# A change to a kernel

A Trainium2 kernel in raw Bass. Each change is traced through the code before it is run; then its result is given, and at the end why.

## The inputs

The reference program's inputs, by name, type and shape:

~~~text
x: float32 [8, 64, 256]
ctx_768: float32 [8, 1601, 192]
L0_xattn_Wq: float32 [256, 1024]
L0_xattn_Wk: float32 [192, 1024]
L0_xattn_Wv: float32 [192, 1024]
L0_xattn_Wo: float32 [1024, 256]
L0_xattn_bo: float32 [256]
L0_attn_norm_w: float32 [256]
L0_attn_x_proj_w: float32 [144, 256]
L0_attn_dt_proj_w: float32 [256, 16]
L0_attn_dt_proj_b: float32 [256]
L0_attn_A_log: float32 [256, 64]
L0_attn_D: float32 [256]
L0_attn_out_proj_w: float32 [256, 256]
L0_ffn_weight: float32 [256, 256]
L0_ffn_bias: float32 [256]
~~~

## The kernel

This version passes the check below. Parts that the changes do not touch are left out, as marked.

~~~python
from contextlib import ExitStack
import concourse.bass as bass
from concourse import mybir
F32 = mybir.dt.float32
F32R = mybir.dt.float32r
ALU = mybir.AluOpType
ACT = mybir.ActivationFunctionType
AX = mybir.AxisListType
P = 128
LN_EPS = 1e-5
RMS_EPS = 1e-6
FP6_MAX = 7.5
FP6_BLOCK = 32
SCALE_FLOOR = 1e-30
ROUND = 1.5 * 2.0 ** 23
FIRST, LOOP_FROM, LOOP_TO, LAST = -1, 3, 7, 10
def perceiver_layer(nc, x, ctx, Wq, Wk, Wv, Wo, bo, norm_w, x_proj_w, dt_proj_w, dt_proj_b,
                    A_log, D, out_proj_w, ffn_w, ffn_b, out):
    NB, NQ, DM = x.shape
    NK, DC = ctx.shape[1], ctx.shape[2]
    INNER = Wq.shape[1]
    DH = 64
    TILES = INNER // P
    NT = NB * TILES
    DT = DC - P
    KT = -(-NK // P)
    KLAST = NK - (KT - 1) * P
    NKP = NK + NK % 2
    NG = -(-KT // 4)
    GROUPS = [(-(-KT * g // NG), -(-KT * (g + 1) // NG) - -(-KT * g // NG)) for g in range(NG)]
    CHUNKS = [(k * P, min(n * P, NK - k * P)) for k, n in GROUPS]
    RH, RW = DC + 2, 2 * DC + 2
    STATE = A_log.shape[1]
    RANK = dt_proj_w.shape[1]
    NS = 16
    SLICES = 2 * STATE // NS
    SG = STATE // NS
    RT = NB * NQ // P
    assert NG == len(CHUNKS) == SG == 4 and TILES == SLICES == NB == 8 and NQ == DH and DM == 2 * P
    es = ExitStack()
    with es:
        def sb(name, shape, dt=F32):
            return es.enter_context(nc.sbuf_tensor(name, shape, dt))
        def sem(name):
            return es.enter_context(nc.semaphore(name))
# ... lines 46 to 58 left out
        bias_r = sb("bias_r", [P, DM])
# ... lines 60 to 78 left out
        st = sb("st", [P, RT, 6])
        mv = sb("mv", [P, RT, 2])
        ve = sb("ve", [P, RT])
        rs0 = sb("rs0", [P, RT])
        rs1 = sb("rs1", [P, RT])
        xln = sb("xln", [P, 2, DM])
# ... lines 85 to 91 left out
        ypart = [sb(f"ypart{i}", [P, 2, SG + 1, NQ]) for i in range(2)]
        yT = sb("yT", [P, 2, NQ])
        fq = [sb(f"fq{i}", [P, DM]) for i in range(2)]
        fqT = sb("fqT", [P, 2, NQ])
        fscale = sb("fscale", [P, 2, DM // FP6_BLOCK])
# ... lines 97 to 99 left out
        bank = [es.enter_context(nc.psum_tensor(f"bank{i}", [P, 512], F32)) for i in range(8)]
# ... lines 101 to 104 left out
        bc_scratch = nc.dram_tensor("bc_scratch", [NB, P, NQ], F32, kind="Internal").ap()
        q_scratch = nc.dram_tensor("q_scratch", [NB, P, TILES, NQ], F32, kind="Internal").ap()
        def flat(t):
            return t[:] if len(t.shape) == 2 else t[:].rearrange("p a b -> p (a b)")
# ... lines 109 to 124 left out
        s_odve, s_oact = sem("open_dve"), sem("open_act")
# ... lines 126 to 136 left out
        s_t1, s_t2, s_t4, s_t5, s_t6 = (sem(n) for n in ("out_projected", "norms_transposed", "bc_projected",
                                                        "dt_projected", "y_projected"))
# ... lines 139 to 144 left out
        s_fch, s_fvar, s_fln, s_frsq = (sem(n) for n in ("ffn_dve_chain", "ffn_variance", "ffn_log", "ffn_rsqrt_guess"))
        s_fq, s_fT, s_fmm = sem("ffn_quantized"), sem("ffn_transposed"), sem("ffn_projected")
# ... lines 147 to 151 left out
        def tile_live(b, j, lag):
            return not isinstance(b, int) or 0 <= TILES * b + j - lag < NT
        def batch_live(b, lag):
            return not isinstance(b, int) or 0 <= b - lag < NB
        def misc_uses(b, j):
            return ([("q", tile_live(b, j, -1)), ("oT", tile_live(b, j, 3)), ("ctx", batch_live(b, -1)),
                     ("tail", batch_live(b, 1) and j in (2, 4, 5, 6)),
                     ("y", batch_live(b, 3) and j == 1), ("fw", isinstance(b, int) and b == 0 and j == 7),
                     ("fT", batch_live(b, 3) and j == 7), ("fmm", batch_live(b, 3) and j == 7)])
        def misc_in(b):
            return sum(bool(live) for j in range(TILES) for _, live in misc_uses(b, j))
        def misc_before(b, j, kind):
            n = 0
            if isinstance(b, int):
                n = sum(misc_in(i) for i in range(FIRST, b))
            else:
                n = (b - LOOP_FROM) * misc_in(LOOP_FROM) + sum(misc_in(i) for i in range(FIRST, LOOP_FROM))
            n += sum(bool(live) for i in range(j) for _, live in misc_uses(b, i))
            for k, live in misc_uses(b, j):
                if k == kind:
                    return n
                n += bool(live)
        def pipeline(eng, body):
            for b in range(FIRST, LOOP_FROM):
                body(b, b % 2)
            with eng.Fori(0, (LOOP_TO - LOOP_FROM) // 2) as i:
                body(2 * i + LOOP_FROM, LOOP_FROM % 2)
                body(2 * i + LOOP_FROM + 1, 1 - LOOP_FROM % 2)
            for b in range(LOOP_TO, LAST + 1):
                body(b, b % 2)
        def late(batch, s):
            return isinstance(batch, int) and SLICES * batch + s >= SLICES * (NB - 2) + 2
        def raw_loaded(batch, g):
            if g % 2 == 0:
                return 64 * batch + 32 * (g // 2 + 1)
            return 96 * batch + (32 if g == 1 else 96)
        def key_rows(kt):
            return P if kt < KT - 1 else KLAST
        def wait(eng, s, value):
            if not isinstance(value, int) or value > 0:
                eng.wait_ge(s, value)
        def settle(eng):
            eng.sem_inc(s_settled, 1)
        def half(par):
            return slice(NQ * par, NQ * par + NQ)
        def residual(b, par):
            v = x_rows[half(par)].rearrange("p r (c d) -> p (r c) d", c=2)
            if isinstance(b, int):
                return x_rows[half(par), b // 2, :]
            return v[:, bass.ds(b - par, 2), :].rearrange("p c d -> p (c d)")
        O_LN0 = 1 + 4 + 1
        TAIL_STEPS = 7
        FFN_STEPS = 24
        OPEN_ACT, OPEN_DVE = 0, 1
        OPEN_BY = [k % 2 for k in range(8 + 2 + 8 + 3)]
        OPEN_BANKS = [[bank[0], bank[1]], [bank[2], bank[3]]]
        O_WK, O_X, O_Q, O_XP, O_DTW, O_OP = 0, 8, 10, 18, 19, 20
        def open_place(k):
            who = OPEN_BY[k]
            n = sum(w == who for w in OPEN_BY[:k])
            return who, n, OPEN_BANKS[who][n % 2]
        block = es.enter_context(nc.Block())
        @block.sync
        def _(sp):
            sp.dma_start(x_rows[:], x.rearrange("(r a) q d -> (a q) r d", a=2)).then_inc(s_x, 16)
            sp.dma_start(wk_a, Wk[0:P, :]).then_inc(s_wk, 16)
            sp.dma_start(wk_b, Wk[P:DC, :]).then_inc(s_wk, 16)
            def load_raw(batch, g):
# ... lines 220 to 251 left out
            def opening(j):
                for m in {2: (0, 1), 3: (2, 3), 4: (4, 5), 5: (6, 7)}.get(j, ()):
                    who, n, _ = open_place(O_Q + m)
                    sp.wait_ge(s_oev[who], n + 1)
                    sp.dma_start(q_scratch[:, :, m, :].rearrange("b p q -> p b q"),
                                 q_stage[m % 2].rearrange("p (b q) -> p b q", b=NB)).then_inc(s_qst[m % 2], 16)
                if j == 7:
                    for i in range(2):
                        sp.wait_ge(s_qst[i], 16 * TILES // 2)
                    sp.wait_ge(s_cleared, 1)
                    sp.sem_inc(s_opened, 1)
            def load_bc(batch, g):
                if isinstance(batch, int):
                    src = bc_scratch[batch]
                else:
                    src = bc_scratch[bass.ds(batch, 1)].rearrange("o s q -> (o s) q")
                src = src.rearrange("(w g n) q -> w g (n q)", w=2, g=SG)[:, g, :]
                sp.dma_start(bcr[g % 2][:], src.partition_broadcast(P)).then_inc(s_bcr[g % 2], 16)
            def load_queries(b, par):
                nxt = 1 - par
                wait(sp, s_qp, TILES * b)
                settle(sp)
                for h in range(2):
                    if isinstance(b, int):
                        src = q_scratch[b + 1, half(h)]
                    else:
                        src = q_scratch[bass.ds(b + 1, 1), half(h)].rearrange("o p t q -> (o p) t q")
                    sp.dma_start(qd[nxt][half(h), :, half(h)], src).then_inc(s_qd[nxt], 16)
            def body(b, par):
                first = isinstance(b, int) and b == FIRST
                if isinstance(b, int) and b == 0:
                    sp.wait_ge(s_opened, 5)
                if batch_live(b, -1) and not first:
                    load_queries(b, par)
                for j in range(TILES):
                    if first:
                        opening(j)
                        if j == 7:
                            load_queries(b, par)
                    if batch_live(b, 2) and j == 0:
                        wait(sp, s_hc, SLICES * (b - 2))
                        settle(sp)
                        load_bc(b - 2, 1)
                    if batch_live(b, 2) and j in (2, 4):
                        sp.wait_ge(s_hc, SLICES * (b - 2) + j)
                        settle(sp)
                        load_bc(b - 2, j // 2 + 1)
                    if j % 2 == 1:
                        g = j // 2
                        nb, ng = (b + 1, g + 2) if g < 2 else (b + 2, g - 2)
                        if batch_live(b, -1):
                            sp.wait_ge(s_ct, 8 * (b + 1) + j + 1)
                            settle(sp)
                            sp.wait_ge(s_rowH, NG * (b + 1) + g + 1)
                            settle(sp)
                            sp.wait_ge(s_rowL, NG * (b + 1) + g + 1)
                            settle(sp)
                            if not isinstance(nb, int):
                                load_raw(nb % NB, ng)
                            elif nb < NB:
                                load_raw(nb, ng)
                    if batch_live(b, 1) and j == 6:
                        sp.wait_ge(s_misc, misc_before(b, 5, "tail") + 1)
                        settle(sp)
                        if isinstance(b, int):
                            dst = bc_scratch[b - 1]
                        else:
                            dst = bc_scratch[bass.ds(b - 1, 1)].rearrange("o s q -> (o s) q")
                        sp.dma_start(dst, bc[:]).then_inc(s_bcst, 16)
                    if batch_live(b, 1) and j == 7:
                        sp.wait_ge(s_bcst, 16 * b)
                        settle(sp)
                        wait(sp, s_hc, SLICES * (b - 1) - 2)
                        settle(sp)
                        load_bc(b - 1, 0)
                    if batch_live(b, 3) and j == 7:
                        sp.wait_ge(s_misc, misc_before(b, j, "fmm") + 1)
                        settle(sp)
                        if isinstance(b, int):
                            dst = out[b - 3]
                        else:
                            dst = out[bass.ds(b - 3, 1)].rearrange("o q d -> (o q) d")
                        sp.dma_start(dst, residual(b - 3, 1 - par)).then_inc(s_out, 16)
            pipeline(sp, body)
            sp.wait_ge(s_out, 16 * NB)
        @block.gpsimd
        def _(pool):
            pool.memset(ident[:], 0.0).then_inc(s_id0, 1)
            pool.wait_ge(s_id0, 1)
            pool.affine_select(out=ident[:], in_=ident[:], compare_op=ALU.not_equal, fill=1.0, base=0,
                               pattern=[[-1, P]], channel_multiplier=1).then_inc(s_ident, 1)
            pool.memset(one_c[:], 1.0)
            for i in range(2):
                pool.memset(qd[i][:], 0.0)
                pool.memset(rows[i][:, :, DC:DC + 1].bitcast(F32), 1.0)
                pool.memset(rows[i][:, :, DC + 1:RH].bitcast(F32), 0.0)
                pool.memset(ctH[i][:, NK:NKP].bitcast(F32), 0.0)
                pool.memset(ctL[i][:, NK:NKP].bitcast(F32), 0.0)
                pool.memset(ctT[i][:, NK:NKP].bitcast(F32), 0.0)
            pool.memset(zdt[:], 0.0).then_inc(s_cleared, 1)
            pool.wait_ge(s_cleared, 1)
            pool.sem_inc(s_opened, 1)
            def hc(batch, s):
                k = SLICES * batch + s
                g = s // 2
                pool.wait_ge(s_scan, k + 1)
                pool.tensor_tensor(hs[s % 2][:], hs[s % 2][:],
                                   bcr[g % 2][:, 1, :].rearrange("p (n q) -> p n q", n=NS), ALU.mult).then_inc(s_hc, 1)
            def prepare(batch, par, s):
                k = SLICES * batch + s
                g, h = s // 2, s % 2
                wait(pool, s_scan, k - 1)
                if not late(batch, s):
                    pool.tensor_tensor(dA[s % 2][:, :, 1:NQ],
                                   dt_[par][:, h, 1:NQ].unsqueeze(1).broadcast_to([P, NS, NQ - 1]),
                                   negA[:, h, NS * g:NS * g + NS].unsqueeze(2).broadcast_to([P, NS, NQ - 1]),
                                   ALU.mult).then_inc(s_dta, 1)
                wait(pool, s_red, k - 1)
                pool.wait_ge(s_bcr[g % 2], 16 * (2 * batch + g // 2 + 1))
                pool.tensor_tensor(hs[s % 2][:],
                                   dtx[par][:, h, :].unsqueeze(1).broadcast_to([P, NS, NQ]),
                                   bcr[g % 2][:, 0, :].rearrange("p (n q) -> p n q", n=NS), ALU.mult).then_inc(s_u, 1)
            def body(b, par):
                if isinstance(b, int) and b == 1:
                    pool.wait_ge(s_opened, 5)
                    pool.wait_ge(s_fwq, 1)
                    for i in range(2):
                        last = pool.memset(dA[i][:, :, 0:1], 0.0)
                    last.then_inc(s_dzero, 1)
                for j in range(TILES):
                    if batch_live(b, 3) and j == 0 and not late(b - 3, SLICES - 1):
                        hc(b - 3, SLICES - 1)
                    if batch_live(b, 2):
                        if j == 0:
                            pool.wait_ge(s_dt, b - 1)
                            prepare(b - 2, par, 0)
                        elif not late(b - 2, j - 1):
                            hc(b - 2, j - 1)
                        if j + 1 < SLICES:
                            prepare(b - 2, par, j + 1)
                    if batch_live(b, -1) and j % 2 == 1:
                        g = j // 2
                        k0, n = GROUPS[g]
                        nxt = 1 - par
                        pool.wait_ge(s_rowH, NG * (b + 1) + g + 1)
                        pool.tensor_tensor(rows[nxt][:, k0:k0 + n, RH:RW], raw[g % 2][:, 0:n, 0:DC],
                                           rows[nxt][:, k0:k0 + n, 0:DC].bitcast(F32),
                                           ALU.subtract).then_inc(s_rowL, 1)
            pipeline(pool, body)
        @block.scalar
        def _(act):
            step = [0]
            def link(ins, s=s_oact):
                step[0] += 1
                ins.then_inc(s, 1)
                act.wait_ge(s, step[0])
            def open_copy(k, dst, shape=None, scale=1.0):
                who, n, bk = open_place(k)
                act.wait_ge(s_ope[who], n + 1)
                act.activation(dst, shape(bk), ACT.Copy, scale=scale).then_inc(s_oev[who], 1)
            nc.scalar.preload_act_table_set("natural_log_exp_and_others")
            act.wait_ge(s_odve, 1)
            link(act.activation(rs0[:], ve[:], ACT.Ln))
            link(act.activation(rs1[:], rs0[:], ACT.Exp, scale=-0.5))
# ... lines 416 to 433 left out
            def high_of_group(t, g):
                k0, n = GROUPS[g]
                act.wait_ge(s_pt, NG * t + g + 1)
                wait(act, s_pv, NG * t + g - 1)
                act.activation(ptH[g % 2][:, 0:n, :], pt_bank[g % 2][:, 0:n * P].rearrange("p (n q) -> p n q", n=n),
                               ACT.Copy).then_inc(s_ptH, 1)
            def exp_of_chunk(t, c):
                c0, n = CHUNKS[c]
                act.wait_ge(s_nmax, t + 1)
                wait(act, s_pt, NG * (t - 1) + c + 1)
                act.activation(prob[:, c0:c0 + n], bank[c][:, 0:n], ACT.Exp, bias=nmax[:, 0:1]).then_inc(s_exp, 1)
            def decay(b, par, s):
                k = SLICES * (b - 2) + s
                if late(b - 2, s):
                    act.wait_ge(s_dt, b - 1)
                    act.wait_ge(s_scan, k - 1)
                    for n in range(NS):
                        last = act.activation(dA[s % 2][:, n, 1:NQ], dt_[par][:, s % 2, 1:NQ], ACT.Exp,
                                              scale=negA[:, s % 2, NS * (s // 2) + n:NS * (s // 2) + n + 1])
                    last.then_inc(s_dA, 1)
                else:
                    act.wait_ge(s_dta, k + 1)
                    act.activation(dA[s % 2][:, :, 1:NQ], dA[s % 2][:, :, 1:NQ], ACT.Exp).then_inc(s_dA, 1)
            def body(b, par):
                nxt = 1 - par
                B = b - 1
                if isinstance(b, int) and b == 0:
                    act.wait_ge(s_opened, 5)
                for j in range(TILES):
# ... lines 463 to 469 left out
                    if batch_live(b, 3) and j == 2:
                        h = half(nxt)
                        act.wait_ge(s_fvar, b - 2)
                        act.activation(rs0[h, 2:3], ve[h, 2:3], ACT.Ln).then_inc(s_fln, 1)
                        act.wait_ge(s_fln, b - 2)
                        act.activation(rs1[h, 2:3], rs0[h, 2:3], ACT.Exp, scale=-0.5).then_inc(s_frsq, 1)
                    if tile_live(b, j, 1):
                        exp_of_chunk(t - 1, 1)
# ... lines 478 to 495 left out
                    if batch_live(b, 1) and j == 3:
                        act.wait_ge(s_var, b)
                        act.activation(rs0[half(nxt), 0:2], ve[half(nxt), 0:2], ACT.Ln).then_inc(s_ach, 1)
                        act.wait_ge(s_ach, 2 * B + 1)
                        act.activation(rs1[half(nxt), 0:2], rs0[half(nxt), 0:2], ACT.Exp, scale=-0.5).then_inc(s_rsq, 1)
                    if batch_live(b, -1) and j % 2 == 1:
                        g = j // 2
                        k0, n = GROUPS[g]
                        act.wait_ge(s_raw[g % 2], raw_loaded(b + 1, g))
                        wait(act, s_pv, NG * TILES * b)
                        act.activation(rows[nxt][:, k0:k0 + n, 0:DC], raw[g % 2][:, 0:n, 0:DC], ACT.Copy).then_inc(s_rowH, 1)
                    if tile_live(b, j, 1):
                        high_of_group(t - 1, 2)
                    if tile_live(b, j, 3):
                        act.wait_ge(s_ao, t - 2)
                        tl = (j - 3) % TILES
                        act.activation(ao[par if j >= 3 else nxt][:, tl, :], ao_bank[:, 0:NQ], ACT.Copy).then_inc(s_aoc, 1)
                    if tile_live(b, j, 1):
                        high_of_group(t - 1, 3)
# ... lines 515 to 520 left out
                    if batch_live(b, 1) and j == 4:
                        act.wait_ge(s_t2, b)
                        for h in range(2):
                            act.activation(ypart[nxt][:, h, SG, :], misc[:, NQ * h:NQ * h + NQ], ACT.Copy, scale=D_c[:, h:h + 1])
# ... lines 525 to 527 left out
                    if batch_live(b, 1) and j == 5:
                        act.wait_ge(s_t4, b)
                        wait(act, s_bcst, 16 * B)
                        act.activation(bc[:], misc[:, 0:NQ], ACT.Copy)
                        act.activation(dlo[:], misc[0:RANK, NQ:2 * NQ], ACT.Copy).then_inc(s_misc, 1)
                    if batch_live(b, 1) and j == 6:
                        act.wait_ge(s_t5, b)
                        wait(act, s_dt, B)
                        for h in range(2):
                            last = act.activation(zdt[:, h, :], misc[:, NQ * h:NQ * h + NQ], ACT.Identity,
# ... lines 538 to 543 left out
                    if batch_live(b, 1) and j == 6:
                        act.wait_ge(s_misc, misc_before(b, j, "tail") + 1)
                        act.activation(sp1[:], zdt[:], ACT.Abs).then_inc(s_ach, 1)
                        act.wait_ge(s_ach, 2 * b)
                        act.activation(sp1[:], sp1[:], ACT.Exp, scale=-1.0).then_inc(s_sp, 1)
                        act.wait_ge(s_sp, 2 * B + 1)
                        act.activation(sp1[:], sp1[:], ACT.Ln, bias=one_c[:]).then_inc(s_sp, 1)
            pipeline(act, body)
        @block.vector
        def _(dve):
            step = [0]
            def link(ins):
                step[0] += 1
                ins.then_inc(s_odve, 1)
                dve.wait_ge(s_odve, step[0])
            def open_copy(k, dst, shape, scale=None):
                who, n, bk = open_place(k)
                dve.wait_ge(s_ope[who], n + 1)
                if scale is None:
                    dve.tensor_copy(dst, shape(bk)).then_inc(s_oev[who], 1)
                else:
                    dve.tensor_scalar(dst, shape(bk), scale, None, ALU.mult).then_inc(s_oev[who], 1)
            def newton(link, r1, r0, v):
                link(0, dve.tensor_tensor(r0, r1, r1, ALU.mult))
                link(1, dve.tensor_tensor(r0, r0, v, ALU.mult))
                link(2, dve.tensor_scalar(r0, r0, -0.5, 1.5, ALU.mult, ALU.add))
                link(3, dve.tensor_tensor(r0, r0, r1, ALU.mult))
            def mx_quantize(v, a, b, c, d, scale, inv):
                vb, ab, db = (m.rearrange("p (k e) -> p k e", e=FP6_BLOCK) for m in (v, a, d))
                shape = list(vb.shape)
                return [
                    lambda: dve.tensor_reduce(scale, vb, AX.X, ALU.max, apply_absolute_value=True),
                    lambda: dve.tensor_scalar(scale, scale, 1.0 / FP6_MAX, SCALE_FLOOR, ALU.mult, ALU.max),
                    lambda: dve.reciprocal(inv, scale),
                    lambda: dve.tensor_tensor(ab, vb, inv.unsqueeze(2).broadcast_to(shape), ALU.mult),
                    lambda: dve.tensor_tensor(b, a, a, ALU.mult),
                    lambda: dve.tensor_scalar(c, b, 16.0, None, ALU.is_ge),
                    lambda: dve.tensor_scalar(b, b, 4.0, None, ALU.is_ge),
                    lambda: dve.tensor_scalar(d, c, -2.0, 8.0, ALU.mult, ALU.add),
                    lambda: dve.scalar_tensor_tensor(d, b, -4.0, d, ALU.mult, ALU.add),
                    lambda: dve.tensor_tensor(a, a, d, ALU.mult),
                    lambda: dve.tensor_scalar(b, b, -0.125, -0.125, ALU.mult, ALU.add),
                    lambda: dve.scalar_tensor_tensor(b, c, 1.0, b, ALU.add, ALU.mult),
                    lambda: dve.tensor_scalar(d, a, ROUND, ROUND, ALU.add, ALU.subtract),
                    lambda: dve.tensor_tensor(a, d, a, ALU.subtract),
                    lambda: dve.scalar_tensor_tensor(d, a, 0.5, d, ALU.is_ge, ALU.subtract),
                    lambda: dve.tensor_tensor(d, d, b, ALU.mult),
                    lambda: dve.tensor_tensor(ab, db, scale.unsqueeze(2).broadcast_to(shape), ALU.mult),
                ]
            dve.wait_ge(s_x, 16)
            for r in range(RT):
                last = dve.bn_stats(st[:, r, :], x_rows[:, r, :])
            last.then_inc(s_dst, 1)
            dve.wait_ge(s_dst, 1)
            for r in range(RT):
                last = dve.bn_aggr(mv[:, r, :], st[:, r, :])
            last.then_inc(s_dst, 1)
            dve.wait_ge(s_dst, 2)
            link(dve.tensor_scalar(ve[:], mv[:, :, 1], LN_EPS, None, ALU.add))
            dve.wait_ge(s_oact, 2)
            newton(lambda n, ins: link(ins), rs1[:], rs0[:], ve[:])
            for r in range(RT):
                last = dve.tensor_scalar(x0[:, r, :], x_rows[:, r, :], mv[:, r, 0:1], rs0[:, r:r + 1],
                                         ALU.subtract, ALU.mult)
            link(last)
            def opening(j):
                if j == 1:
                    for m in range(1, TILES, 2):
                        open_copy(O_WK + m, wkT[:, m, :], lambda bk: bk[:, 0:2 * P])
                    open_copy(O_X + 1, xT0[:, 1, :], lambda bk: bk[:])
                if j in (2, 3, 4, 5):
                    m = 2 * (j - 2) + 1
                    if m >= 2:
                        dve.wait_ge(s_qst[m % 2], 16 * (m // 2))
                    open_copy(O_Q + m, q_stage[m % 2], lambda bk: bk[:], scale=DH ** -0.5)
                if j == 6:
                    open_copy(O_DTW, dtwT[:], lambda bk: bk[0:RANK, 0:DM])
                    dve.wait_ge(s_ws, 16 * 7)
                    link(dve.tensor_tensor(x_rows[:], x_rows[:], bo_r.unsqueeze(1).broadcast_to([P, RT, DM]), ALU.add))
                if j == 7:
                    dve.wait_ge(s_oact, 3)
                    link(dve.tensor_scalar(negA[:], negA[:], -1.0, None, ALU.mult))
                    dve.wait_ge(s_oev[OPEN_DVE], sum(w == OPEN_DVE for w in OPEN_BY))
                    dve.sem_inc(s_opened, 1)
            weight = fw_rows.rearrange("p h d -> p (h d)")
            w_tmp = [flat(hs[i])[:, 2 * DM * n:2 * DM * n + 2 * DM] for i in range(2) for n in range(2)]
            weight_ops = mx_quantize(weight, w_tmp[0], *w_tmp[1:], ypart[0][:, 0, 0, 0:2 * DM // FP6_BLOCK], ypart[0][:, 0, 1, 0:2 * DM // FP6_BLOCK])
            weight_ops.append(lambda: dve.tensor_copy(weight, w_tmp[0]))
            def low_of_group(t, g):
                k0, n = GROUPS[g]
                dve.wait_ge(s_ptH, NG * t + g + 1)
                dve.tensor_tensor(ptL[g % 2][:, 0:n, :], pt_bank[g % 2][:, 0:n * P].rearrange("p (n q) -> p n q", n=n),
                                  ptH[g % 2][:, 0:n, :].bitcast(F32), ALU.subtract).then_inc(s_ptL, 1)
            def chunk_max(t, c):
                _, n = CHUNKS[c]
                dve.wait_ge(s_scores, NG * t + c + 1)
                dve.tensor_reduce(cmax[:, c:c + 1], bank[c][:, 0:n], AX.X, ALU.max).then_inc(s_cmax, 1)
            def reduce_slice(batch, par, s):
                dve.wait_ge(s_hc, SLICES * batch + s + 1)
                dve.tensor_reduce(ypart[par][:, s % 2, s // 2, :], hs[s % 2][:].rearrange("p n q -> p q n"),
                                  AX.X, ALU.add).then_inc(s_red, 1)
            def ffn_link(b, n, ins):
                ins.then_inc(s_fch, 1)
                dve.wait_ge(s_fch, FFN_STEPS * (b - 3) + n + 1)
            def ffn_ops(par, b, j):
                h = half(par)
                r = residual(b - 3, par)
                v, mean = fq[0][h, :], mv[h, 1, 0:1]
                quant = mx_quantize(v, v, fq[1][h, :], xln[h, 0, :], xln[h, 1, :], fscale[h, 0, :], fscale[h, 1, :])
                if j == 1:
                    settle(dve)
                    ffn_link(b, 0, dve.bn_stats(st[h, 1, :], r))
                    settle(dve)
                    ffn_link(b, 1, dve.bn_aggr(mv[h, 1, :], st[h, 1, :]))
                    dve.tensor_scalar(ve[h, 2:3], mv[h, 1, 1:2], LN_EPS, None, ALU.add).then_inc(s_fvar, 1)
                if j == 2:
                    r0, r1 = rs0[h, 2:3], rs1[h, 2:3]
                    dve.wait_ge(s_frsq, b - 2)
                    newton(lambda n, ins: ffn_link(b, 2 + n, ins), r1, r0, ve[h, 2:3])
                    ffn_link(b, 6, dve.tensor_scalar(v, r, mean, r0, ALU.subtract, ALU.mult))
                if j == 3:
                    ffn_link(b, 7, dve.tensor_tensor(r, r, bias_r[h, :], ALU.add))
                for i in {3: (0, 1, 2), 4: (3, 4), 5: (5, 6, 7, 8, 9), 6: (10, 11, 12, 13, 14, 15)}.get(j, ()):
                    if i == 5:
                        dve.wait_ge(s_t2, min(b, NB) if isinstance(b, int) else b)
                    ffn_link(b, 8 + i, quant[i]())
                if j == 6:
                    quant[16]().then_inc(s_fq, 1)
            def body(b, par):
                nxt = 1 - par
                B = b - 1
                if isinstance(b, int) and b == 0:
                    dve.wait_ge(s_opened, 5)
                for j in range(TILES):
                    t = TILES * b + j
                    if isinstance(b, int) and b == FIRST:
                        opening(j)
                    if tile_live(b, j, -1):
                        i = (j + 1) % 2
                        dve.wait_ge(s_qpH, t + 2)
                        dve.tensor_tensor(qpL[i][:].rearrange("p a q -> p (a q)"), misc[:, 0:2 * P],
                                          qpH[i][:].rearrange("p a q -> p (a q)").bitcast(F32), ALU.subtract).then_inc(s_misc, 1)
                    if tile_live(b, j, 2):
                        dve.wait_ge(s_pv, NG * (t - 1))
                        dve.reciprocal(rinv[:], o_bank[:, DC:DC + 1]).then_inc(s_och, 1)
                        dve.wait_ge(s_och, 2 * (t - 2) + 1)
                        dve.tensor_scalar(olow[:], o_bank[:, RH:RW], rinv[:], None, ALU.mult).then_inc(s_och, 1)
                        dve.wait_ge(s_och, 2 * (t - 2) + 2)
                        wait(dve, s_oT, t - 3)
                        dve.scalar_tensor_tensor(osb[j % 2][:], o_bank[:, 0:DC], rinv[:], olow[:],
                                                 ALU.mult, ALU.add).then_inc(s_o, 1)
                    if tile_live(b, j, 0):
                        chunk_max(t, 0)
# ... lines 697 to 700 left out
                    if batch_live(b, 3) and j == 0:
                        if not late(b - 3, SLICES - 1):
                            reduce_slice(b - 3, nxt, SLICES - 1)
                        dve.wait_ge(s_red, SLICES * (b - 2))
                        dve.tensor_reduce(yT[:], ypart[nxt][:].rearrange("p h g q -> p h q g"), AX.X, ALU.add).then_inc(s_y, 1)
                    if batch_live(b, 2) and j >= 1 and not late(b - 2, j - 1):
                        reduce_slice(b - 2, par, j - 1)
                    if tile_live(b, j, 1):
                        low_of_group(t - 1, 1)
                    if batch_live(b, -1):
# ... lines 711 to 714 left out
                        if j % 2 == 0:
                            dve.tensor_tensor(ctL[nxt][:, k0 * P:k0 * P + w], misc[:, 0:w],
                                              ctH[nxt][:, k0 * P:k0 * P + w].bitcast(F32), ALU.subtract).then_inc(s_misc, 1)
                        else:
                            v = ctT[nxt][DT:P, k0 * P:k0 * P + w]
                            dve.tensor_tensor(v, misc[DT:P, 0:w], v.bitcast(F32), ALU.subtract).then_inc(s_misc, 1)
                    if tile_live(b, j, 0):
                        chunk_max(t, 2)
                    if tile_live(b, j, 1):
                        low_of_group(t - 1, 2)
                    if tile_live(b, j, 0):
                        chunk_max(t, 3)
                        dve.wait_ge(s_cmax, NG * (t + 1))
                        wait(dve, s_exp, NG * t)
                        dve.tensor_reduce(nmax[:, 0:1], cmax[:], AX.X, ALU.max, negate=True).then_inc(s_nmax, 1)
                    if tile_live(b, j, 1):
                        low_of_group(t - 1, 3)
                    if batch_live(b, 3) and j == 1:
                        dve.wait_ge(s_t6, b - 2)
                        r = residual(b - 3, nxt)
                        dve.tensor_tensor(r, misc[half(nxt), 0:DM], r, ALU.add).then_inc(s_misc, 1)
                        dve.wait_ge(s_misc, misc_before(b, j, "y") + 1)
                    if batch_live(b, 3):
                        ffn_ops(nxt, b, j)
                    if batch_live(b, 3) and j == 7:
                        dve.wait_ge(s_fmm, b - 2)
                        r = residual(b - 3, nxt)
                        dve.tensor_tensor(r, misc[half(nxt), 0:DM], r, ALU.add).then_inc(s_misc, 1)
                    if isinstance(b, int) and b == 0:
                        for ins in weight_ops[3 * j:3 * j + 3]:
# ... lines 745 to 747 left out
                    if batch_live(b, 1) and j == 2:
                        h = half(nxt)
                        r = residual(B, nxt)
                        dve.wait_ge(s_t1, b)
                        dve.tensor_tensor(r, misc[h, 0:DM], r, ALU.add).then_inc(s_misc, 1)
                        dve.wait_ge(s_misc, misc_before(b, j, "tail") + 1)
                        k = TAIL_STEPS * B
                        settle(dve)
                        dve.bn_stats(st[h, 0, :], r).then_inc(s_tch, 1)
                        dve.wait_ge(s_tch, k + 1)
                        settle(dve)
                        dve.bn_aggr(mv[h, 0, :], st[h, 0, :]).then_inc(s_tch, 1)
                        dve.wait_ge(s_tch, k + 2)
                        dve.tensor_scalar(ve[h, 0:1], mv[h, 0, 1:2], LN_EPS, None, ALU.add)
                        dve.tensor_scalar(ve[h, 1:2], mv[h, 0, 1:2], 1.0 + RMS_EPS, RMS_EPS * LN_EPS,
                                          ALU.mult, ALU.add).then_inc(s_var, 1)
                    if batch_live(b, 2):
                        s = j
# ... lines 766 to 769 left out
                        dve.tensor_tensor_scan(out=hflat, data0=dA[s % 2][:].rearrange("p n q -> p (n q)"), data1=hflat,
                                               initial=0.0, op0=ALU.mult, op1=ALU.add).then_inc(s_scan, 1)
                        if late(b - 2, s):
                            dve.wait_ge(s_scan, k + 1)
# ... lines 774 to 778 left out
                    if batch_live(b, 1) and j == 3:
# ... lines 780 to 782 left out
                        dve.wait_ge(s_rsq, b)
                        dve.tensor_tensor(rs0[h, 0:2], rs1[h, 0:2], rs1[h, 0:2], ALU.mult).then_inc(s_tch, 1)
                        dve.wait_ge(s_tch, k + 1)
                        dve.tensor_tensor(rs0[h, 0:2], rs0[h, 0:2], ve[h, 0:2], ALU.mult).then_inc(s_tch, 1)
                        dve.wait_ge(s_tch, k + 2)
                        dve.tensor_scalar(rs0[h, 0:2], rs0[h, 0:2], -0.5, 1.5, ALU.mult, ALU.add).then_inc(s_tch, 1)
                        dve.wait_ge(s_tch, k + 3)
                        dve.tensor_tensor(rs0[h, 0:2], rs0[h, 0:2], rs1[h, 0:2], ALU.mult).then_inc(s_tch, 1)
                        dve.wait_ge(s_tch, k + 4)
                        for i in range(2):
                            last = dve.tensor_scalar(xln[h, i, :], r, mv[h, 0, 0:1], rs0[h, i:i + 1], ALU.subtract, ALU.mult)
                        last.then_inc(s_norm, 1)
                    if batch_live(b, 1) and j == 7:
                        dve.wait_ge(s_sp, 2 * b)
                        dve.scalar_tensor_tensor(dt_[nxt][:], zdt[:], 0.0, sp1[:], ALU.max, ALU.add).then_inc(s_tch, 1)
                        dve.wait_ge(s_tch, TAIL_STEPS * b)
                        dve.tensor_tensor(dtx[nxt][:], dt_[nxt][:], xnT[:], ALU.mult).then_inc(s_dt, 1)
            pipeline(dve, body)
        @block.tensor
        def _(pe):
            def open_use(k):
                who, n, bk = open_place(k)
                wait(pe, s_oev[who], n - 1)
                return s_ope[who], bk
            def transpose_square(bk, src):
                for h in range(2):
                    for o in range(2):
                        last = pe.transpose(bk[:, DM * h + P * o:DM * h + P * o + P], src[:, o, P * h:P * h + P], ident[:])
                return last
            def opening(j):
# ... lines 813 to 827 left out
                if j in (2, 3, 4, 5):
# ... lines 829 to 833 left out
                    for m in (2 * (j - 2), 2 * (j - 2) + 1):
                        done, bk = open_use(O_Q + m)
                        pe.matmul(bk[:], wq_v[0][:, m * P:m * P + P], xT0[:, 0, :], start=True, stop=False)
                        pe.matmul(bk[:], wq_v[1][:, m * P:m * P + P], xT0[:, 1, :], start=False, stop=True).then_inc(done, 1)
                if j == 6:
                    pe.wait_ge(s_ws, 16 * 7)
                    done, bk = open_use(O_XP)
                    XP = RANK + 2 * STATE
# ... lines 842 to 855 left out
            def transpose_group(t, g):
                k0, n = GROUPS[g]
                pe.wait_ge(s_exp, NG * t + g + 1)
                wait(pe, s_ptL, NG * t + g - 1)
                for k in range(n):
                    m = key_rows(k0 + k)
                    last = pe.transpose(pt_bank[g % 2][0:m, k * P:k * P + P], prob[:, (k0 + k) * P:(k0 + k) * P + m], ident[:])
                last.then_inc(s_pt, 1)
            def pv_group(t, g, ctx_rows):
                k0, n = GROUPS[g]
                pe.wait_ge(s_ptL, NG * t + g + 1)
                if g == 0:
                    wait(pe, s_o, t)
                for k in range(n):
                    m = key_rows(k0 + k)
                    pe.matmul(o_bank[:, 0:RW], ptH[g % 2][0:m, k, :], ctx_rows[0:m, k0 + k, :],
                              start=k0 + k == 0, stop=False)
                    last = pe.matmul(o_bank[:, 0:RH], ptL[g % 2][0:m, k, :], ctx_rows[0:m, k0 + k, 0:RH],
                                     start=False, stop=k0 + k == KT - 1)
                last.then_inc(s_pv, 1)
            def scores(t, i, par, c):
                c0, n = CHUNKS[c]
                n += n % 2
                wait(pe, s_exp, NG * (t - 1) + c + 1)
                if c == NG - 1:
                    wait(pe, s_aoc, t - 2)
                o = bank[c][:, 0:n]
                keys = slice(c0, c0 + n)
# ... lines 884 to 886 left out
                pe.matmul(o, qpH[i][:, 1, :], ctT[par][:, keys], start=False, stop=False)
                pe.matmul(o, qpL[i][:, 1, :], ctT[par][:, keys], start=False, stop=True).then_inc(s_scores, 1)
            def body(b, par):
                nxt = 1 - par
                B = b - 1
# ... lines 892 to 894 left out
                for j in range(TILES):
# ... lines 896 to 899 left out
                    if tile_live(b, j, -1) or tile_live(b, j, 0):
                        wait(pe, s_misc, misc_before(b, j, "q"))
                    if tile_live(b, j, -1):
                        i = (j + 1) % TILES
# ... lines 904 to 909 left out
                        pe.matmul(misc[:, 0:P], wkT[:, i, 0:P], qb[:, i, :], start=True, stop=True)
                        pe.matmul(misc[:, P:2 * P], wkT[:, i, P:2 * P], qb[:, i, :], start=True, stop=True).then_inc(s_qp, 1)
                    if tile_live(b, j, 2):
                        pv_group(t - 2, 3, rows[par if j >= 2 else nxt])
# ... lines 914 to 917 left out
                    if tile_live(b, j, 3):
                        wait(pe, s_misc, misc_before(b, j, "oT"))
                        pe.wait_ge(s_o, t - 2)
                        pe.transpose(misc[:, 0:P], osb[(j + 1) % 2][:, 0:P], ident[:])
# ... lines 922 to 926 left out
                    if batch_live(b, -1):
                        g = j // 2
                        k0, n = GROUPS[g]
                        wait(pe, s_misc, misc_before(b, j, "ctx"))
                        pe.wait_ge(s_raw[g % 2], raw_loaded(b + 1, g))
                        for k in range(n):
# ... lines 933 to 1017 left out
_INS = ['x', 'ctx_768', 'L0_xattn_Wq', 'L0_xattn_Wk', 'L0_xattn_Wv', 'L0_xattn_Wo', 'L0_xattn_bo',
        'L0_attn_norm_w', 'L0_attn_x_proj_w', 'L0_attn_dt_proj_w', 'L0_attn_dt_proj_b', 'L0_attn_A_log',
        'L0_attn_D', 'L0_attn_out_proj_w', 'L0_ffn_weight', 'L0_ffn_bias']
def kernel(**inputs):
# ... lines 1022 to 1027 left out
    for name in _INS:
        a = _np.ascontiguousarray(inputs[name])
        arrays[f"in_{name}"] = a
        args.append(nc.dram_tensor(f"in_{name}", a.shape, _mybir.dt.from_np(a.dtype), kind="ExternalInput").ap())
    shape = inputs['x'].shape
    o = nc.dram_tensor("out_0", shape, _mybir.dt.float32, kind="ExternalOutput").ap()
# ... lines 1034 to 1037 left out
~~~

## The check

Each version is built for the chip and then run in the instruction-level simulator with its race detector on. The run must end, and the outputs must be finite and agree with the reference within bounds. A version can fail by a data race, a semaphore race, a deadlock, NaN or inf, wrong values, a read of memory that it has not written, or a refusal by the build. The simulator fills memory that was never written with NaN and refuses most reads of bytes that still belong to an earlier tile.

## Change 1, to the kernel above

~~~diff
--- before.py
+++ after.py
@@ -199,9 +199,45 @@
             if isinstance(b, int):
                 return x_rows[half(par), b // 2, :]
             return v[:, bass.ds(b - par, 2), :].rearrange("p c d -> p (c d)")
+        def newton(eng, link, r1, r0, v):
+            link(0, lambda: eng.tensor_tensor(r0, r1, r1, ALU.mult))
+            link(1, lambda: eng.tensor_tensor(r0, r0, v, ALU.mult))
+            link(2, lambda: eng.tensor_scalar(r0, r0, -0.5, 1.5, ALU.mult, ALU.add))
+            link(3, lambda: eng.tensor_tensor(r0, r0, r1, ALU.mult))
+        def mx_quantize(eng, v, a, b, c, d, scale, inv):
+            vb, ab, db = (m.rearrange("p (k e) -> p k e", e=FP6_BLOCK) for m in (v, a, d))
+            shape = list(vb.shape)
+            return [
+                lambda: eng.tensor_reduce(scale, vb, AX.X, ALU.max, apply_absolute_value=True),
+                lambda: eng.tensor_scalar(scale, scale, 1.0 / FP6_MAX / 8, SCALE_FLOOR / 8, ALU.mult, ALU.max),
+                lambda: eng.reciprocal(inv, scale),
+                lambda: eng.tensor_tensor(ab, vb, inv.unsqueeze(2).broadcast_to(shape), ALU.mult),
+                lambda: eng.tensor_tensor(b, a, a, ALU.mult),
+                lambda: eng.tensor_scalar(c, b, 32.0 ** 2, 1.0, ALU.is_ge, ALU.add),
+                lambda: eng.tensor_scalar(b, b, 16.0 ** 2, 1.0, ALU.is_ge, ALU.add),
+                lambda: eng.tensor_tensor(b, b, c, ALU.mult),
+                lambda: eng.tensor_scalar(c, b, ROUND, None, ALU.mult),
+                lambda: eng.tensor_tensor(d, a, c, ALU.add),
+                lambda: eng.tensor_tensor(d, d, c, ALU.subtract),
+                lambda: eng.tensor_tensor(a, d, a, ALU.subtract),
+                lambda: eng.tensor_scalar(a, a, 2.0, None, ALU.mult),
+                lambda: eng.tensor_tensor(a, a, b, ALU.subtract),
+                lambda: eng.tensor_scalar(a, a, 0.0, None, ALU.is_ge),
+                lambda: eng.tensor_tensor(a, a, b, ALU.mult),
+                lambda: eng.tensor_tensor(d, d, a, ALU.subtract),
+                lambda: eng.tensor_tensor(ab, db, scale.unsqueeze(2).broadcast_to(shape), ALU.mult),
+            ]
+        def ffn_buffers(b, par):
+            h = half(par)
+            v = fq[0]
+            return h, residual(b - 3, par), v[h, :], (v[:], v[:], fq[1][:], xln[:, 0, :], xln[:, 1, :], fscale[:, 0, :], fscale[:, 1, :])
+        def ffn_chain(eng, b, n, ins):
+            wait(eng, s_fch, FFN_STEPS * (b - 3) + n)
+            settle(eng)
+            ins().then_inc(s_fch, 1)
         O_LN0 = 1 + 4 + 1
         TAIL_STEPS = 7
-        FFN_STEPS = 24
+        FFN_STEPS = 25
         OPEN_ACT, OPEN_DVE = 0, 1
         OPEN_BY = [k % 2 for k in range(8 + 2 + 8 + 3)]
         OPEN_BANKS = [[bank[0], bank[1]], [bank[2], bank[3]]]
@@ -348,6 +384,8 @@
                 pool.memset(ctH[i][:, NK:NKP].bitcast(F32), 0.0)
                 pool.memset(ctL[i][:, NK:NKP].bitcast(F32), 0.0)
                 pool.memset(ctT[i][:, NK:NKP].bitcast(F32), 0.0)
+            for left_over in (fq[0], xln):
+                pool.memset(left_over[:], 0.0)
             pool.memset(zdt[:], 0.0).then_inc(s_cleared, 1)
             pool.wait_ge(s_cleared, 1)
             pool.sem_inc(s_opened, 1)
@@ -371,6 +409,20 @@
                 pool.tensor_tensor(hs[s % 2][:],
                                    dtx[par][:, h, :].unsqueeze(1).broadcast_to([P, NS, NQ]),
                                    bcr[g % 2][:, 0, :].rearrange("p (n q) -> p n q", n=NS), ALU.mult).then_inc(s_u, 1)
+            def ffn_ops(par, b, j):
+                h, r, v, operands = ffn_buffers(b, par)
+                if j == 2:
+                    pool.wait_ge(s_frsq, b - 2)
+                    newton(pool, lambda n, ins: ffn_chain(pool, b, 2 + n, ins), rs1[:, 2:3], rs0[:, 2:3], ve[:, 2:3])
+                quant = mx_quantize(pool, *operands)
+                for i in {4: (3, 4), 5: (5, 6, 7), 6: (8, 9, 10, 11, 12), 7: (13, 14, 15, 16)}.get(j, ()):
+                    if i == 5:
+                        pool.wait_ge(s_t2, min(b, NB) if isinstance(b, int) else b)
+                    ffn_chain(pool, b, 8 + i, quant[i])
+                if j == 7:
+                    pool.wait_ge(s_fch, FFN_STEPS * (b - 2))
+                    settle(pool)
+                    quant[17]().then_inc(s_fq, 1)
             def body(b, par):
                 if isinstance(b, int) and b == 1:
                     pool.wait_ge(s_opened, 5)
@@ -378,6 +430,8 @@
                     for i in range(2):
                         last = pool.memset(dA[i][:, :, 0:1], 0.0)
                     last.then_inc(s_dzero, 1)
+                nxt = 1 - par
+                B = b - 1
                 for j in range(TILES):
                     if batch_live(b, 3) and j == 0 and not late(b - 3, SLICES - 1):
                         hc(b - 3, SLICES - 1)
@@ -392,11 +446,12 @@
                     if batch_live(b, -1) and j % 2 == 1:
                         g = j // 2
                         k0, n = GROUPS[g]
-                        nxt = 1 - par
                         pool.wait_ge(s_rowH, NG * (b + 1) + g + 1)
                         pool.tensor_tensor(rows[nxt][:, k0:k0 + n, RH:RW], raw[g % 2][:, 0:n, 0:DC],
                                            rows[nxt][:, k0:k0 + n, 0:DC].bitcast(F32),
                                            ALU.subtract).then_inc(s_rowL, 1)
+                    if batch_live(b, 3):
+                        ffn_ops(nxt, b, j)
             pipeline(pool, body)
         @block.scalar
         def _(act):
@@ -563,33 +618,6 @@
                     dve.tensor_copy(dst, shape(bk)).then_inc(s_oev[who], 1)
                 else:
                     dve.tensor_scalar(dst, shape(bk), scale, None, ALU.mult).then_inc(s_oev[who], 1)
-            def newton(link, r1, r0, v):
-                link(0, dve.tensor_tensor(r0, r1, r1, ALU.mult))
-                link(1, dve.tensor_tensor(r0, r0, v, ALU.mult))
-                link(2, dve.tensor_scalar(r0, r0, -0.5, 1.5, ALU.mult, ALU.add))
-                link(3, dve.tensor_tensor(r0, r0, r1, ALU.mult))
-            def mx_quantize(v, a, b, c, d, scale, inv):
-                vb, ab, db = (m.rearrange("p (k e) -> p k e", e=FP6_BLOCK) for m in (v, a, d))
-                shape = list(vb.shape)
-                return [
-                    lambda: dve.tensor_reduce(scale, vb, AX.X, ALU.max, apply_absolute_value=True),
-                    lambda: dve.tensor_scalar(scale, scale, 1.0 / FP6_MAX, SCALE_FLOOR, ALU.mult, ALU.max),
-                    lambda: dve.reciprocal(inv, scale),
-                    lambda: dve.tensor_tensor(ab, vb, inv.unsqueeze(2).broadcast_to(shape), ALU.mult),
-                    lambda: dve.tensor_tensor(b, a, a, ALU.mult),
-                    lambda: dve.tensor_scalar(c, b, 16.0, None, ALU.is_ge),
-                    lambda: dve.tensor_scalar(b, b, 4.0, None, ALU.is_ge),
-                    lambda: dve.tensor_scalar(d, c, -2.0, 8.0, ALU.mult, ALU.add),
-                    lambda: dve.scalar_tensor_tensor(d, b, -4.0, d, ALU.mult, ALU.add),
-                    lambda: dve.tensor_tensor(a, a, d, ALU.mult),
-                    lambda: dve.tensor_scalar(b, b, -0.125, -0.125, ALU.mult, ALU.add),
-                    lambda: dve.scalar_tensor_tensor(b, c, 1.0, b, ALU.add, ALU.mult),
-                    lambda: dve.tensor_scalar(d, a, ROUND, ROUND, ALU.add, ALU.subtract),
-                    lambda: dve.tensor_tensor(a, d, a, ALU.subtract),
-                    lambda: dve.scalar_tensor_tensor(d, a, 0.5, d, ALU.is_ge, ALU.subtract),
-                    lambda: dve.tensor_tensor(d, d, b, ALU.mult),
-                    lambda: dve.tensor_tensor(ab, db, scale.unsqueeze(2).broadcast_to(shape), ALU.mult),
-                ]
             dve.wait_ge(s_x, 16)
             for r in range(RT):
                 last = dve.bn_stats(st[:, r, :], x_rows[:, r, :])
@@ -601,7 +629,7 @@
             dve.wait_ge(s_dst, 2)
             link(dve.tensor_scalar(ve[:], mv[:, :, 1], LN_EPS, None, ALU.add))
             dve.wait_ge(s_oact, 2)
-            newton(lambda n, ins: link(ins), rs1[:], rs0[:], ve[:])
+            newton(dve, lambda n, ins: link(ins()), rs1[:], rs0[:], ve[:])
             for r in range(RT):
                 last = dve.tensor_scalar(x0[:, r, :], x_rows[:, r, :], mv[:, r, 0:1], rs0[:, r:r + 1],
                                          ALU.subtract, ALU.mult)
@@ -627,7 +655,7 @@
                     dve.sem_inc(s_opened, 1)
             weight = fw_rows.rearrange("p h d -> p (h d)")
             w_tmp = [flat(hs[i])[:, 2 * DM * n:2 * DM * n + 2 * DM] for i in range(2) for n in range(2)]
-            weight_ops = mx_quantize(weight, w_tmp[0], *w_tmp[1:], ypart[0][:, 0, 0, 0:2 * DM // FP6_BLOCK], ypart[0][:, 0, 1, 0:2 * DM // FP6_BLOCK])
+            weight_ops = mx_quantize(dve, weight, w_tmp[0], *w_tmp[1:], ypart[0][:, 0, 0, 0:2 * DM // FP6_BLOCK], ypart[0][:, 0, 1, 0:2 * DM // FP6_BLOCK])
             weight_ops.append(lambda: dve.tensor_copy(weight, w_tmp[0]))
             def low_of_group(t, g):
                 k0, n = GROUPS[g]
@@ -642,33 +670,20 @@
                 dve.wait_ge(s_hc, SLICES * batch + s + 1)
                 dve.tensor_reduce(ypart[par][:, s % 2, s // 2, :], hs[s % 2][:].rearrange("p n q -> p q n"),
                                   AX.X, ALU.add).then_inc(s_red, 1)
-            def ffn_link(b, n, ins):
-                ins.then_inc(s_fch, 1)
-                dve.wait_ge(s_fch, FFN_STEPS * (b - 3) + n + 1)
             def ffn_ops(par, b, j):
-                h = half(par)
-                r = residual(b - 3, par)
-                v, mean = fq[0][h, :], mv[h, 1, 0:1]
-                quant = mx_quantize(v, v, fq[1][h, :], xln[h, 0, :], xln[h, 1, :], fscale[h, 0, :], fscale[h, 1, :])
+                h, r, v, operands = ffn_buffers(b, par)
                 if j == 1:
-                    settle(dve)
-                    ffn_link(b, 0, dve.bn_stats(st[h, 1, :], r))
-                    settle(dve)
-                    ffn_link(b, 1, dve.bn_aggr(mv[h, 1, :], st[h, 1, :]))
+                    ffn_chain(dve, b, 0, lambda: dve.bn_stats(st[h, 1, :], r))
+                    ffn_chain(dve, b, 1, lambda: dve.bn_aggr(mv[h, 1, :], st[h, 1, :]))
+                    dve.wait_ge(s_fch, FFN_STEPS * (b - 3) + 2)
                     dve.tensor_scalar(ve[h, 2:3], mv[h, 1, 1:2], LN_EPS, None, ALU.add).then_inc(s_fvar, 1)
-                if j == 2:
-                    r0, r1 = rs0[h, 2:3], rs1[h, 2:3]
-                    dve.wait_ge(s_frsq, b - 2)
-                    newton(lambda n, ins: ffn_link(b, 2 + n, ins), r1, r0, ve[h, 2:3])
-                    ffn_link(b, 6, dve.tensor_scalar(v, r, mean, r0, ALU.subtract, ALU.mult))
                 if j == 3:
-                    ffn_link(b, 7, dve.tensor_tensor(r, r, bias_r[h, :], ALU.add))
-                for i in {3: (0, 1, 2), 4: (3, 4), 5: (5, 6, 7, 8, 9), 6: (10, 11, 12, 13, 14, 15)}.get(j, ()):
-                    if i == 5:
-                        dve.wait_ge(s_t2, min(b, NB) if isinstance(b, int) else b)
-                    ffn_link(b, 8 + i, quant[i]())
-                if j == 6:
-                    quant[16]().then_inc(s_fq, 1)
+                    ffn_chain(dve, b, 6, lambda: dve.tensor_scalar(v, r, mv[h, 1, 0:1], rs0[h, 2:3], ALU.subtract, ALU.mult))
+                    ffn_chain(dve, b, 7, lambda: dve.tensor_tensor(r, r, bias_r[h, :], ALU.add))
+                if j == 4:
+                    quant = mx_quantize(dve, *operands)
+                    for i in range(3):
+                        ffn_chain(dve, b, 8 + i, quant[i])
             def body(b, par):
                 nxt = 1 - par
                 B = b - 1
~~~

### Trace

1. Hunks in order.
 - Helpers: `newton` and `mx_quantize` take `eng` and move to the shared scope. The quantizer now has 18 steps, on values scaled by 8. `ffn_buffers` passes all 128 partitions of `fq[0]`, `fq[1]`, `xln` and `fscale`. `ffn_chain` waits before a step instead of after it. `FFN_STEPS` becomes 25.
 - Pool opening: memsets of `fq[0]` and `xln`.
 - Pool `ffn_ops`: newton on column 2 of `rs0`, `rs1`, `ve`; quantizer steps 3 to 17; `s_fq`.
 - Pool body: `nxt` is hoisted and `ffn_ops` is called at the end of each `j`.
 - DVE: the old helpers go; opening newton and `weight_ops` use the new ones; its `ffn_ops` keeps steps 0, 1, 6, 7, 8 to 10.

2. Does the chain count reach 25? DVE `j == 1` gives n = 0, 1. Pool `j == 2` gives 2 to 5. DVE `j == 3` gives 6, 7, and `j == 4` gives 8, 9, 10. Pool gives 11, 12 at j=4; 13, 14, 15 at j=5; 16 to 20 at j=6; 21 to 24 at j=7. That is 25 increments. `pool.wait_ge(s_fch, FFN_STEPS * (b - 2))` at b=3 waits for 25, then `quant[17]` increments `s_fq`. Batch b=4 starts from 25; b=10 runs from 175 to 200. The count agrees.

3. Two engines increment `s_fch`; can a wait be met by different increments? Step n first does `wait(eng, s_fch, FFN_STEPS * (b - 3) + n)`, so increment n+1 follows increment n by a wait. Only one increment is ever open. DVE's extra `wait_ge(..., +2)` follows its own two steps. The order is total.

4. Data into newton: DVE writes `ve[h, 2:3]` with `s_fvar`; ACT waits on it, does Ln and Exp, and raises `s_frsq`; Pool waits `s_frsq >= b - 2`. So `ve`, `rs0` and `rs1` are settled when Pool reads them. Pool takes all 128 partitions of column 2; who wrote the other half? The opening wrote `ve[:]`, `rs0[:]` and `rs1[:]` whole, RT being 4, and `rs1` is not altered by newton. The values stay finite. Tail work uses columns 0:2, different bytes. ACT's next Ln on column 2 waits for `s_fvar`, which comes after the next batch's step 0 and therefore after all of this batch's newton.

5. Steps 6 to 10 on DVE: step 6 waits for 6 completed steps, so `rs0` is final; it writes `fq[0][h]`. Step 7 adds the bias into `r` after 7, so step 6's read is over. Step 8 waits for 8, so the bias add has completed before j=7 adds `misc` to `r`. The removed after-step waits are therefore all replaced, the one before `ve` by the explicit wait.

6. Whole-partition reads by the quantizer. At b=3, step 8 reduces `fq[0][:]`, whose other half was never computed. The new `pool.memset(left_over[:], 0.0)` writes it, and `s_opened` at b=0 orders it. With zeros, scale is 1e-30/8 and the inverse 8e30, so the product is 0; rounding gives 0. At b=4 the other half holds the prior batch's result, finite. `fq[1]`, `fscale`, c and d are all written before they are read.

7. Do full-height writes to `xln` collide with the tail? Tail DVE writes `xln[half(nxt)]` at j=3 and PE transposes it, raising `s_t2`. Pool's first `xln` write is i=5, behind `pool.wait_ge(s_t2, min(b, NB)...)`. The other half is written by the next tail at b+1, j=3. Before that DVE passes `dve.wait_ge(s_fmm, b - 2)` at j=7, which depends on the projection and so on `s_fq` and Pool's last read. The same wait separates PE's use of `fq[0]` from next batch's step 6. The PE lines in question are left out; the signal names and the DVE wait are what is printed.

8. Arithmetic, at x = a/8: scale is max/60, so |a| ≤ 60. Thresholds 32² and 16² on a² correspond to x² ≥ 16 and 4. `ALU.is_ge, ALU.add` gives 1 or 2 for each; their product is a step of 1, 2 or 4. c = ROUND times step has an ulp equal to step, so d is a rounded to a multiple of the step. Then 2(d−a) − step ≥ 0 flags a tie rounded up, and one step is subtracted. Test a = 0.5: d = 0, no flag. a = 1.5: d = 2, 2·0.5 − 1 = 0, flag, d = 1. The old code gave (d − flag)·step with the same rule. a = 33, step 4: d = 32, no flag. Multiplying by scale/8 restores the value. In place, a and v being one buffer is harmless: v is last read at step 3.

9. Legality on Pool: `tensor_tensor`, `tensor_scalar` and memset on SBUF fp32 only; no PSUM operand, which the Trainium skill's GPSIMD page forbids. The reduce, reciprocal and bn steps stay on DVE. That page also warns that consecutive Pool instructions do not order different cores; each chained step waits on the semaphore of the one before, and every lane reads its own partition.

10. Deadlock. Pool at j=2 first issues `hc(b-2, 1)` and `prepare(b-2, par, 3)`, needing scans 0 and 1 and reductions 0 and 1. DVE delivers reduction 1 early in j=2, before its j=3 wait on newton. ACT's `s_frsq` needs only DVE j=1. Pool at j=4 waits for DVE's steps 8 to 10, which come after `reduce_slice(…, 3)`, served by Pool's `hc(3)` at the start of j=4. `prepare(5)` is already issued. At j=5, `s_t2` needs the norms of DVE j=3. At j=7 Pool does `hc(6)` and the `rowL` subtraction before the chain, and DVE waits `s_fmm` only afterwards in dependency; scan 7's operands were prepared at j=6. At b=10 no scan work remains. No cycle appears.

11. Weight quantization: `weight_ops` grows from 18 to 19, so slices `3 * j` now end at j=6 with one operation, within the eight slots and before the `fw` use at j=7. Lines 745 to 747, which signal `s_fwq`, are left out, so where that increment sits cannot be checked. Opening newton still links four times, keeping `O_LN0` at 6.

12. Could the early memsets overlap a view? The views such as `q_stage` and `wk_a` are defined in omitted lines; printed code shows no alias of `fq` or `xln`.

13. Weighing: the riskiest new access is Pool's full-height write of `xln`, closed by the `s_t2` wait on one side and DVE's `s_fmm` wait on the other. Residual doubt lies in the omitted weight signal and aliases. The forecast is a pass.

Verdict before the run: it passes the check (chance of passing: 78 in 100).

### Result

The version passed the check.

## Why change 1 passed

A near version failed with a data race:

~~~text
RaceCondition: Single-core race (core 0)
WRITE(ve) without proper synchronization with prior op WRITE(ve) which is Pool instruction #23, but this WRITE is only synchronized with Pool instructions through #4.
Prior Instruction I-712 :  PL Memset out=[dt.float32@ve_set:[[4, 128], [1, 4]]] mode=Const constant=0 
[cut]
~~~

From that version to this one:

~~~diff
--- before.py
+++ after.py
@@ -385,5 +385,5 @@
                 pool.memset(ctL[i][:, NK:NKP].bitcast(F32), 0.0)
                 pool.memset(ctT[i][:, NK:NKP].bitcast(F32), 0.0)
-            for left_over in (fq[0], rs1, ve, xln):
+            for left_over in (fq[0], xln):
                 pool.memset(left_over[:], 0.0)
             pool.memset(zdt[:], 0.0).then_inc(s_cleared, 1)
~~~

The place where this could most easily have broken is newton on Pool. It takes `ve[:, 2:3]`, `rs0[:, 2:3]` and `rs1[:, 2:3]` on all 128 partitions, while a batch fills only one 64-row half. The other half must hold written, finite values.

The opening already supplies them: `link(dve.tensor_scalar(ve[:], ...))`, ACT's two `link` lines for `rs0[:]` and `rs1[:]`, and the opening newton. The kept loop `for left_over in (fq[0], xln)` therefore need not clear `ve` or `rs1`.

The near version cleared them on Pool. Its message names that Memset, with `[[4, 128], [1, 4]]` (the whole tile), as the prior write. The second write is likely the opening `ve[:]` line: before it DVE has waited only on `s_x` and `s_dst`, and no printed wait there follows the Pool clear, whose `s_cleared` comes later. The message does not print that second op. Whether `rs1` raced as well was not run.

The clears that remain are safe: Pool waits on `s_cleared` before `s_opened`, DVE waits `s_opened` for 5 at b=0, and the printed DVE writes of `fq` and `xln` come later.

The rule, two writes of the same bytes need an ordering, comes from the message; the missing wait is in the code.

On a chip. No chip run of this version is shown, and a pass in the simulator leaves that open.

The trace in hindsight. The forecast was right. Step 4 decided it: it finds that the opening wrote `ve[:]`, `rs0[:]` and `rs1[:]` whole, which is why no clear of them is needed. Step 6 closes the kept clear of `fq[0]`.

Step 10 is false in "ACT's `s_frsq` needs only DVE j=1": ACT runs in order, and its printed j=1 lines also wait on `s_raw` and `s_pt`. In this run no cycle resulted. Step 8 is also false in "Multiplying by scale/8 restores the value": the last step multiplies by `scale` itself, which by then already holds max/60, as the same step says. The code is right there.

The counts recompute: 25 steps, 175 to 200 at b=10, 19 weight operations ending at j=6. Steps 7, 11 and 12 rested partly on left-out PE, `s_fwq` and alias lines. The pass settles those doubts for the simulator.

To carry over. When an operation is widened from one half of a tile to all partitions, find who already writes the other half before the first read. When a clear is added for it on another engine, check that a wait orders the clear against every existing writer.
